# A change to a kernel

A Trainium2 kernel in raw Bass. Each change is traced through the code before it is run; then its result is given, and at the end why.

## The inputs

From the reference program:

~~~python
kernel_name = 'mk_adj_ffn_d2_adj_r2_2837a0'
~~~

The reference program's inputs, by name, type and shape:

~~~text
x: float32 [128, 128, 128]
adj: int32 [128, 128]
L0_gnn_W: float32 [128, 128]
L0_gnn_a: float32 [256, 1]
L0_ffn_Wg: float32 [128, 8]
L0_ffn_bg: float32 [8]
L0_ffn_bias: float32 [8]
L0_ffn_W1: float32 [8, 128, 256]
L0_ffn_b1: float32 [8, 256]
L0_ffn_W2: float32 [8, 256, 128]
L0_ffn_b2: float32 [8, 128]
L1_gnn_W: float32 [4, 128, 32]
L1_gnn_a: float32 [4, 64]
L1_ffn_gate_w: float32 [128, 8]
L1_ffn_gate_b: float32 [8]
L1_ffn_W1: float32 [8, 128, 256]
L1_ffn_b1: float32 [8, 256]
L1_ffn_W2: float32 [8, 256, 128]
L1_ffn_b2: float32 [8, 128]
~~~

## The kernel

This version passes the check below. Parts that the changes do not touch are left out, as marked.

~~~python
from contextlib import ExitStack
import concourse.bass as bass
from concourse import mybir
F32 = mybir.dt.float32
BF16 = mybir.dt.bfloat16
I32 = mybir.dt.int32
U32 = mybir.dt.uint32
ALU = mybir.AluOpType
ACT = mybir.ActivationFunctionType
AX_X = mybir.AxisListType.X
P = 128
QG = 4
TQ = 8
RQ = 4
NE = 8
HID = 256
PAIRS = [(a, b) for a in range(NE) for b in range(a + 1, NE)]
NPAIR = len(PAIRS)
ROW = P + 5
# ... lines 20 to 22 left out
EPS = 1e-5
ALPHA = 0.2
MASKED = -9.0e15
NEVER = -3.0e38
def build_program(nc, x, adj, gnn_w, gnn_a, gate_w, gate_b, w1, b1, w2, b2, consts, out):
    NG = x.shape[0]
    NQ = NG // QG
    NB = NQ // RQ
    RG = QG * RQ
# ... lines 32 to 41 stand in the diff
        def sb(name, shape, dt=F32):
            return ctx.enter_context(nc.sbuf_tensor(name, shape, dt))
        def sem(name):
            return ctx.enter_context(nc.semaphore(name))
        X = sb("X", [P, NG, ROW])
        ident = sb("ident", [P, P])
# ... lines 48 to 53 left out
        W = [sb(f"W{l}", [P, P]) for l in range(2)]
        WT = [sb(f"WT{l}", [P, P]) for l in range(2)]
        A = [sb(f"A{l}", [P, 2, HEADS[l]]) for l in range(2)]
        wa1 = [sb(f"wa1_{l}", [P, HEADS[l], P]) for l in range(2)]
        wa2 = [sb(f"wa2_{l}", [P, HEADS[l], P]) for l in range(2)]
        Wg = [sb(f"Wg{l}", [P, NE]) for l in range(2)]
        gb_in = sb("gb_in", [P, 3, NE])
        gbias = [sb(f"gbias{l}", [P, NE]) for l in range(2)]
# ... lines 62 to 73 stand in the diff
        nmx = two("nmx", [P, 4])
        negm = [sb(f"negm{k}", [P, 4]) for k in range(4)]
        rel = two("rel", [P, 4 * P])
        es = two("es", [P, 4 * P])
        ps = two("ps", [P, 4 * P])
        pT = two("pT", [P, 4 * P])
        rowsum = [sb(f"rowsum{k}", [P, QG * max(HEADS)]) for k in range(4)]
# ... lines 81 to 84 left out
        xn2 = two("xn2", [P, QG, P])
        xn2T = two("xn2T", [P, QG * P])
        lg = sb("lg", [P, RG, NE])
        m1 = sb("m1", [P, RG])
        lm = sb("lm", [P, RG, NE])
        EX = sb("EX", [P, RG, NE])
# ... lines 91 to 96 stand in the diff
        code = sb("code", [P, RG])
        den = sb("den", [P, RG])
        cw = sb("cw", [P, RG, NE])
        cwh = sb("cwh", [P, RG, NE])
        pc = sb("pc", [P, (RG + 1) * NPAIR], BF16)
        slm = sb("slm", [P, RG, NPAIR])
# ... lines 103 to 106 left out
        revidx, pow2, pow2x2 = (cst[:, k * NE:(k + 1) * NE] for k in range(3))
        pairconst, region, grow_region, grow_lower, grow_upper = (
# ... lines 109 to 114 left out
        wpair = sb("wpair", [P, RG, 2])
# ... lines 116 to 133 left out
        ya = two("ya", [P, P])
        yo = [sb(f"yo{k}", [P, P]) for k in range(4)]
        bank = [ctx.enter_context(nc.psum_tensor(f"bank{k}", [P, 512], F32)) for k in range(8)]
        T_, H_, E_, PT_, O_, G_ = bank[0], bank[1], bank[2:4], bank[4], bank[5:7], bank[7]
        XT_, HH_, Y_ = bank[0:2], bank[2:6], bank[6:8]
        consts_in, consts_dve, consts_pool = sem("consts_in"), sem("consts_dve"), sem("consts_pool")
# ... lines 140 to 148 stand in the diff
        pT_done, pT_copied, o_done = sem("pT_done"), sem("pT_copied"), sem("o_done")
        rinv_done, hp_done, mn_done, ex_done = sem("rinv_done"), sem("hp_done"), sem("mn_done"), sem("ex_done")
        pos_added, resid_done = sem("pos_added"), sem("resid_done")
        x2T_done, x2T_copied, logits_done, lg_done = sem("x2T_done"), sem("x2T_copied"), sem("logits_done"), sem("lg_done")
        route, lm_done, EX_done, pc_done = sem("route"), sem("lm_done"), sem("EX_done"), sem("pc_done")
        ranks_done, slots_done, scattered = sem("ranks_done"), sem("slots_done"), sem("scattered")
        plan, tvals_done, tableT_done, table_done = sem("plan"), sem("tvals_done"), sem("tableT_done"), sem("table_done")
        padded, absorbed = sem("padded"), sem("absorbed")
        staged_upper = sem("staged_upper")
        xs_in = [sem(f"xs_in{k}") for k in range(TQ)]
        xsn_done, staged, xsT_done, xsT_copied = sem("xsn_done"), sem("staged"), sem("xsT_done"), sem("xsT_copied")
        hh_done, act_done, y_done, ya_done, yo_done = sem("hh_done"), sem("act_done"), sem("y_done"), sem("ya_done"), sem("yo_done")
        y_out = [sem(f"y_out{k}") for k in range(4)]
        base_reset, placing = sem("base_reset"), sem("placing")
# ... lines 163 to 171 stand in the diff
                step(t, t % RQ, t // RQ)
        def tile_steps(eng, step, tail):
            for t in range(TQ):
                step(t, t % TQ, 0)
            with eng.Fori(1, NT // TQ) as b:
# ... lines 177 to 182 left out
        def there(t, lag, n):
            return not isinstance(t, int) or 0 <= t - lag < n
        def wait(eng, s, value):
            if not isinstance(value, int) or value > 0:
                eng.wait_ge(s, value)
# ... lines 188 to 199 left out
        def graph(q, g, lo, hi):
            if isinstance(q, int):
                return X[:, QG * q + g, lo:hi]
            return X[:, bass.ds(q * QG + g, 1), lo:hi].rearrange("p a d -> p (a d)")
# ... lines 204 to 207 left out
        def each(t, n):
            return t.unsqueeze(2).to_broadcast([P, t.shape[1], n])
        def along(t, k):
            return t.unsqueeze(1).to_broadcast([P, k, t.shape[1]])
# ... lines 212 to 216 left out
        def _(sp):
# ... lines 218 to 238 left out
            for l in range(2):
# ... lines 240 to 258 left out
                sp.wait_ge(table_done, l + 1)
# ... lines 260 to 270 left out
        def _(pool):
# ... lines 272 to 284 left out
            pool.memset(ident[:, :], 0.0).then_inc(consts_pool, 1)
# ... lines 286 to 289 left out
                               pattern=[[-1, P]], channel_multiplier=1)
            pool.affine_select(out=lower[:, :], in_=lower[:, :], compare_op=ALU.is_ge, fill=1.0, base=0,
                               pattern=[[-1, P]], channel_multiplier=1).then_inc(consts_pool, 1)
            def pool_held(s, value):
# ... lines 294 to 339 stand in the diff
                        pool_held(yo_done, NT * l + t + 1)
                        pool.indirect_dma_start(result, bass.IndirectOffsetOnAxis(
                            ap=xs[j][:, ROW - 1:ROW].bitcast(U32), axis=0), yo[j % 4][:, :], None,
                            bounds_check=NG * P - 1, oob_is_err=False).then_inc(y_out[j % 4], 16)
                tile_steps(pool, store_rows, 0)
        @block.tensor
        def _(pe):
            pe.wait_ge(consts_pool, 4)
            pe.wait_ge(consts_in, 16 * N_CONSTS)
            for l in range(2):
                mm = pe.transpose(bank[l][:, 0:P], W[l][:, :], ident[:, :])
            mm.then_inc(setup_pe, 1)
            pe.wait_ge(setup_act, 2)
            for l in range(2):
                for c in range(2):
                    mm = pe.matmul(bank[2 + 2 * l + c][:, 0:HEADS[l] * P], WT[l][:, :], each(A[l][:, c, :], P),
                                   start=True, stop=True)
            mm.then_inc(setup_pe, 1)
            pe.wait_ge(setup_act, 6)
            pe.wait_ge(consts_dve, 3)
            for l in range(2):
                H = HEADS[l]
                hs = P // H
# ... lines 363 to 370 stand in the diff
                    mm.then_inc(xT_done, 1)
                def project(t, j):
                    if not there(t, 1, NQ):
                        return
                    G = l * NQ + t - 1
                    wait(pe, h_copied, G)
                    pe.wait_ge(xT_copied, G + 1)
                    for g in range(QG):
                        mm = pe.matmul(H_[:, g * P:(g + 1) * P], xnT[(j - 1) % 2][:, g * P:(g + 1) * P], W[l][:, :],
                                       start=True, stop=True)
                    mm.then_inc(h_done, 1)
                def scores(t, j, u0):
                    q, ph, u, n, exists = unit(l, t, j, u0, "scores")
# ... lines 384 to 387 left out
                    wait(pe, e_done, n - 1)
                    pe.matmul(e[:, :], identb[:, :], along(maskneg[:, :], 4), start=True, stop=False)
                    if l == 0:
                        pe.matmul(e[:, :], wa2[0][:, 0, :], xT[:, :], start=False, stop=False)
                        for g in range(QG):
                            mm = pe.matmul(e[:, g * P:(g + 1) * P], xT[:, g * P:(g + 1) * P], wa1[0][:, 0, :],
                                           start=False, stop=(g == QG - 1))
                    else:
                        xg = xT[:, u * P:(u + 1) * P]
                        pe.matmul(e[:, :], xg, wa1[1][:, :, :], start=False, stop=False)
                        for h in range(H):
                            mm = pe.matmul(e[:, h * P:(h + 1) * P], wa2[1][:, h, :], xg,
                                           start=False, stop=(h == H - 1))
                    mm.then_inc(s_done, 1)
                def turn(t, j, u0):
                    q, ph, u, n, exists = unit(l, t, j, u0, "turn")
# ... lines 404 to 407 left out
                    for i in range(4):
                        mm = pe.transpose(PT_[:, i * P:(i + 1) * P], ps[k][:, i * P:(i + 1) * P], ident[:, :])
                    mm.then_inc(pT_done, 1)
                def mix(t, j, u0):
                    q, ph, u, n, exists = unit(l, t, j, u0, "mix")
                    if not exists:
                        return
                    G = l * NQ + q
                    k = ph % 2 if l == 0 else u % 2
                    if u == 0:
                        pe.wait_ge(h_copied, G + 1)
                        wait(pe, hp_done, G - 1)
                    pe.wait_ge(pT_copied, n + 1)
                    for i in range(4):
                        p_i = pT[k][:, i * P:(i + 1) * P]
                        if l == 0:
                            c = slice(i * P, (i + 1) * P)
                        else:
                            c = slice(u * P + i * hs, u * P + (i + 1) * hs)
# ... lines 427 to 455 stand in the diff
                        mm = pe.matmul(G_[:, s * NPAIR:width], onesb[:, :], pc[:, 0:width - s * NPAIR],
                                       start=False, stop=(s == RG))
                    mm.then_inc(ranks_done, 1)
                def step(t, j, B):
                    if l == 0:
                        turn(t, j, 0)
                        transposes2(t, j)
                        mix(t, j, 0)
                        transposes(t, j)
                        logits(t, j, B)
                        project(t, j)
                        scores(t, j, 0)
                        ranks(t, j, B)
                    else:
                        for u in range(4):
                            mix(t, j, u)
                            turn(t, j, u)
                            scores(t, j, u)
                            if u == 0:
                                transposes2(t, j)
                            elif u == 1:
                                transposes(t, j)
                                logits(t, j, B)
# ... lines 479 to 485 stand in the diff
                mm.then_inc(tableT_done, 1)
                def tile(t, j, b):
                    T = NT * l + t
                    if there(t, 0, NT):
                        pe.wait_ge(xsn_done, T + 1)
                        pe.transpose(XT_[j % 2][:, 0:P], xsn[j % 4][:, :], ident[:, :]).then_inc(xsT_done, 1)
                    if there(t, 1, NT):
# ... lines 493 to 496 left out
                        for c in range(4):
                            mm = pe.matmul(HH_[k][:, c * P:(c + 1) * P],
                                           wst[k][:, c // 2, (c % 2) * P:(c % 2 + 1) * P], xsT[k % 2][:, :],
                                           start=True, stop=True)
                        mm.then_inc(hh_done, 1)
                    if there(t, 2, NT):
                        k = (j - 2) % 4
                        wait(pe, yo_done, T - 3)
                        pe.wait_ge(act_done, T - 1)
                        for e in range(2):
# ... lines 507 to 509 left out
                            for c in range(2):
                                mm = pe.matmul(y, hh[k % 2][:, 2 * e + c, :],
                                               wst[k][:, e, SECOND + c * P:SECOND + (c + 1) * P],
                                               start=False, stop=(c == 1))
                        mm.then_inc(y_done, 1)
                tile_steps(pe, tile, 2)
        @block.scalar
        def _(act):
# ... lines 518 to 522 left out
            for l in range(2):
                for c, wa in enumerate((wa1, wa2)):
                    act.activation(wa[l][:, :, :].rearrange("p h d -> p (h d)"),
                                   bank[2 + 2 * l + c][:, 0:HEADS[l] * P], ACT.Copy).then_inc(setup_act, 1)
            for l in range(2):
                H = HEADS[l]
                def copy_xT(t, j):
                    if there(t, 1, NQ):
                        act.wait_ge(xT_done, l * NQ + t)
                        act.activation(xnT[(j - 1) % 2][:, :], T_[:, :], ACT.Copy).then_inc(xT_copied, 1)
                def copy_h(t, j):
                    if there(t, 1, NQ):
                        act.wait_ge(h_done, l * NQ + t)
                        act.activation(hsb[(j - 1) % 4][:, :], H_[:, :], ACT.Copy).then_inc(h_copied, 1)
                def rectify(t, j, u0):
                    q, ph, u, n, exists = unit(l, t, j, u0, None)
                    if exists:
                        k = ph % 2 if l == 0 else u % 2
                        act.wait_ge(max_done, n + 1)
                        act.activation(rel[k][:, :], E_[k][:, :], ACT.Relu, scale=1.0 - ALPHA).then_inc(rel_done, 1)
                def exps(t, j, u0):
                    q, ph, u, n, exists = unit(l, t, j, u0, "exps")
                    if exists:
                        k = ph % 2 if l == 0 else u % 2
                        act.wait_ge(e_done, n + 1)
                        for i in range(4):
                            ins = act.activation(ps[k][:, i * P:(i + 1) * P], es[k][:, i * P:(i + 1) * P], ACT.Exp,
                                                 bias=negm[ph if l == 0 else u][:, i:i + 1],
                                                 accum_out=rowsum[ph][:, 4 * u + i:4 * u + i + 1])
                        ins.then_inc(p_done, 1)
                def copy_pT(t, j, u0):
                    q, ph, u, n, exists = unit(l, t, j, u0, "turn")
                    if exists:
                        k = ph % 2 if l == 0 else u % 2
                        act.wait_ge(pT_done, n + 1)
                        act.activation(pT[k][:, :], PT_[:, :], ACT.Copy).then_inc(pT_copied, 1)
                def exp_neg(t, j):
                    if there(t, 4, NQ):
# ... lines 561 to 594 stand in the diff
                            copy_pT(t, j, u)
                            if u == 0:
                                copy_x2T(t, j)
                            elif u == 1:
                                copy_xT(t, j)
                            elif u == 2:
                                exp_neg(t, j)
# ... lines 602 to 608 stand in the diff
                act.wait_ge(scattered, 16 * NG * (l + 1))
                zero_ends(act, range(1, NPAIR, 2))
                func = ACT.Gelu if l else ACT.Relu
                act.wait_ge(experts_in, 16 * 3 * NE * (l + 1))
                act.wait_ge(packed, (l + 1) * PACK_LINKS)
                act.wait_ge(table_done, l + 1)
                def tile(t, j, b):
                    T = NT * l + t
                    if there(t, 0, NT):
                        col = slice(t, t + 1) if isinstance(t, int) else bass.ds(t, 1)
                        expert = act.value_load(table[2:3, col], min_val=0, max_val=NE - 1)
                        act.activation(wst[j % 4][:, 1, :], experts[:, bass.ds(expert, 1), :].rearrange(
                            "p a c -> p (a c)"), ACT.Copy).then_inc(staged_upper, 1)
                        act.wait_ge(xsT_done, T + 1)
                        act.activation(xsT[j % 2][:, :], XT_[j % 2][:, 0:P], ACT.Copy).then_inc(xsT_copied, 1)
                    if there(t, 1, NT):
                        k = (j - 1) % 4
                        act.wait_ge(hh_done, T)
                        for c in range(4):
                            ins = act.activation(hh[k % 2][:, c, :], HH_[k][:, c * P:(c + 1) * P], func,
                                                 bias=wst[k][:, c // 2, HID + c % 2:HID + c % 2 + 1])
                        ins.then_inc(act_done, 1)
# ... lines 631 to 634 left out
        def _(dve):
            def linker(s, before, links):
                done = [0]
                def run(ins):
                    done[0] += 1
                    assert done[0] <= links
                    ins.then_inc(s, 1)
                    dve.wait_ge(s, before + done[0])
                return run
            def held(s, value):
                dve.wait_ge(s, value)
                dve.sem_inc(absorbed, 1)
            dve.wait_ge(consts_in, 16 * N_CONSTS)
            dve.tensor_scalar(maskneg[:, :], adj_i[:, :], 0, MASKED, ALU.is_le, ALU.mult).then_inc(consts_dve, 1)
            dve.tensor_tensor(gbias[0][:, :], gb_in[:, 0, :], gb_in[:, 1, :], ALU.add).then_inc(consts_dve, 1)
            dve.tensor_copy(gbias[1][:, :], gb_in[:, 2, :]).then_inc(consts_dve, 1)
# ... lines 651 to 665 stand in the diff
                    if not exists:
                        return
                    k = ph % 2 if l == 0 else u % 2
                    dve.wait_ge(s_done, n + 1)
                    dve.tensor_reduce(nmx[k][:, :], E_[k][:, :].rearrange("p (b c) -> p b c", b=4), AX_X, ALU.max,
# ... lines 671 to 674 left out
                def leaky(t, j, u0):
                    q, ph, u, n, exists = unit(l, t, j, u0, "leaky")
# ... lines 677 to 680 left out
                    dve.scalar_tensor_tensor(es[k][:, :], E_[k][:, :], ALPHA, rel[k][:, :], ALU.mult,
                                             ALU.add).then_inc(e_done, 1)
                def weigh(t, j):
                    if not there(t, 4, NQ):
                        return
                    G = l * NQ + t - 4
                    k = j % 2
                    dve.wait_ge(o_done, t - 3 if l == 0 else NQ + (t - 3) * QG)
                    dve.reciprocal(rinv[:, 0:QG * H], rowsum[j][:, 0:QG * H]).then_inc(rinv_done, 1)
                    dve.wait_ge(rinv_done, G + 1)
                    dve.tensor_tensor(hp[k][:, :].rearrange("p (b c) -> p b c", b=QG * H),
                                      O_[j % 2][:, :].rearrange("p (b c) -> p b c", b=QG * H),
                                      each(rinv[:, 0:QG * H], P // H), ALU.mult).then_inc(hp_done, 1)
                    dve.wait_ge(hp_done, G + 1)
                    dve.tensor_scalar(mn[k][:, :], hp[k][:, :], 0.0, None, ALU.min).then_inc(mn_done, 1)
                def residual(t, j):
# ... lines 697 to 699 left out
                    G = l * NQ + q
                    k = j % 2
                    h3 = hp[k][:, :].rearrange("p (g d) -> p g d", g=QG)
                    dve.scalar_tensor_tensor(h3, h3, 0.0, xcols(q, 0, P), ALU.max, ALU.add).then_inc(pos_added, 1)
                    dve.wait_ge(pos_added, G + 1)
# ... lines 705 to 768 stand in the diff
                    ranks = G_[:, 0:RG * NPAIR].rearrange("p (g c) -> p g c", g=RG)
                    link(dve.tensor_tensor(slm[:, :, :], ranks, along(base[:, :], RG), ALU.add))
                    link(dve.tensor_tensor(slm[:, :, :], slm[:, :, :],
                                           pc[:, 0:RG * NPAIR].rearrange("p (g c) -> p g c", g=RG), ALU.mult))
                    link(dve.tensor_reduce(slotf[:, :], slm[:, :, :], AX_X, ALU.add))
                    dve.tensor_scalar(of_batch(idx_rows[l], b), slotf[:, :], 1.0, None, ALU.mult)
                    dve.tensor_tensor(base[:, :], base[:, :], G_[:, RG * NPAIR:(RG + 1) * NPAIR],
                                      ALU.add).then_inc(slots_done, 1)
                def step(t, j, B):
                    if l == 0:
                        maxima(t, j, 0)
                        weigh(t, j)
# ... lines 781 to 787 stand in the diff
                        for u in range(4):
                            leaky(t, j, u)
                            maxima(t, j, u)
# ... lines 791 to 798 stand in the diff
                            else:
                                choose(t, j, B)
                link = linker(packed, l * PACK_LINKS, PACK_LINKS)
                dve.wait_ge(b2_in, 16 * (l + 1))
# ... lines 803 to 807 left out
                link(dve.scalar_tensor_tensor(b2_rows[:, :], b2_part[:, 1, :], ident[0:3, 1:2], b2_rows[:, :],
                                            ALU.mult, ALU.add))
                link(dve.scalar_tensor_tensor(experts[0:3, :, LAST:PACK].bitcast(BF16),
                                            b2_part[:, 2, :].rearrange("p (e d) -> p e d", e=NE), ident[0:3, 2:3],
                                            b2_rows[:, :].rearrange("p (e d) -> p e d", e=NE), ALU.mult, ALU.add))
                if l:
# ... lines 814 to 820 stand in the diff
                link(V.tensor_copy(base_i[:, :], base[:, :]))
                link(V.tensor_tensor(cnt[:, :], base[:, :], region, ALU.subtract))
                link(V.tensor_scalar(cnt_i[:, :], cnt[:, :], float(P - 1), None, ALU.add))
                link(V.tensor_scalar(cnt_j[:, :], cnt_i[:, :], P.bit_length() - 1, None, ALU.arith_shift_right))
                link(V.tensor_copy(ntile[:, :], cnt_j[:, :]))
                link(V.tensor_tensor_scan(cum[:, :], ones_pair[:, :], ntile[:, :], 0.0, ALU.mult, ALU.add))
# ... lines 827 to 837 left out
                V.scalar_tensor_tensor(tvals[:, :, 0], tstart[:, :], float(P), tvals[:, :, 0], ALU.mult,
                                       ALU.add).then_inc(tvals_done, 1)
                V.wait_ge(tableT_done, l + 1)
                V.tensor_copy(table[:, :], T_[0:3, 0:TB]).then_inc(table_done, 1)
                V.wait_ge(experts_in, 16 * 3 * NE * (l + 1))
                V.wait_ge(table_done, l + 1)
                def tile(t, j, b):
                    T = NT * l + t
                    if there(t, 0, NT):
# ... lines 847 to 849 left out
                        dve.tensor_scalar(xsn[j % 4][:, :], xs[j][:, 0:P], xs[j][:, P:P + 1], xs[j][:, P + 1:P + 2],
                                          ALU.subtract, ALU.mult).then_inc(xsn_done, 1)
# ... lines 852 to 864 left out
def shape_constants(np, n_graphs):
    cap = n_graphs * P + P
    e = np.arange(NE)
    lo, hi = np.array(PAIRS).T
# ... lines 869 to 895 left out
~~~

## The check

Each version is built for the chip and then run in the instruction-level simulator with its race detector on. The run must end, and the outputs must be finite and agree with the reference within bounds. A version can fail by a data race, a semaphore race, a deadlock, NaN or inf, wrong values, a read of memory that it has not written, or a refusal by the build. The simulator fills memory that was never written with NaN and refuses most reads of bytes that still belong to an earlier tile.

## Change 1, to the kernel above

~~~diff
--- before.py
+++ after.py
@@ -32,10 +32,11 @@
     NT = NG + NPAIR - 1
     CAP = NG * P + P
     HEADS = (1, gnn_w[1].shape[0])
+    MOMENTS = NQ + 5
     N_CONSTS = 7 + len(gate_b) + 2 * HEADS[1]
-    ROUTE_LINKS, PLACE_LINKS, PLAN_LINKS, PACK_LINKS = 23, 3, 21, 8
+    ROUTE_LINKS, PLACE_LINKS, PLAN_LINKS, PACK_LINKS = 24, 3, 21, 8
     TB = 2 * P
-    assert NT <= TB and NB >= 3 and P % HEADS[1] == 0
+    assert NT <= TB and NB >= 4 and P % HEADS[1] == 0
     rows_dram = nc.dram_tensor("rows_by_pair", (NPAIR * CAP + P, ROW), F32).ap()
     between = nc.dram_tensor("between_blocks", (NG, P, P), F32).ap()
     with ExitStack() as ctx:
@@ -62,12 +63,10 @@
         experts = sb("experts", [P, NE, PACK])
         def two(name, shape, dt=F32):
             return [sb(f"{name}{k}", shape, dt) for k in range(2)]
-        mv = two("mv", [P, QG, 2])
-        mv2 = two("mv2", [P, QG, 2])
-        st = two("st", [P, QG, 6])
-        st2 = two("st2", [P, QG, 6])
+        mv = two("mv", [P, 2, QG, 2])
+        st = two("st", [P, 2, QG, 6])
         shift2 = two("shift2", [P, QG])
-        neghalf = sb("neghalf", [P, QG])
+        neghalf = sb("neghalf", [P, 2 * QG])
         xn = two("xn", [P, QG, P])
         xnT = two("xnT", [P, QG * P])
         hsb = [sb(f"hsb{k}", [P, QG * P]) for k in range(4)]
@@ -91,6 +90,7 @@
         eq = sb("eq", [P, RG, NE])
         c1 = sb("c1", [P, RG])
         oh = sb("oh", [P, RG, NE])
+        lgb = sb("lgb", [P, RG, NE])
         l2 = sb("l2", [P, RG, NE])
         sel = sb("sel", [P, RG, NE])
         tmp8 = sb("tmp8", [P, RG, NE])
@@ -140,9 +140,8 @@
         setup_pe, setup_act = sem("setup_pe"), sem("setup_act")
         experts_in, b2_in, packed = sem("experts_in"), sem("b2_in"), sem("packed")
         x_in = [sem(f"x_in{j}") for j in range(RQ)]
-        moments, rstd, xn_ready = sem("moments"), sem("rstd"), sem("xn_ready")
-        moments2, rstd2, xn2_ready = sem("moments2"), sem("rstd2"), sem("xn2_ready")
-        stats_done, stats2_done, eps_added = sem("stats_done"), sem("stats2_done"), sem("eps_added")
+        stats_done, moments, eps_added, rstd = sem("stats_done"), sem("moments"), sem("eps_added"), sem("rstd")
+        xn_ready, xn2_ready, centred2 = sem("xn_ready"), sem("xn2_ready"), sem("centred2")
         xT_done, xT_copied, h_done, h_copied = sem("xT_done"), sem("xT_copied"), sem("h_done"), sem("h_copied")
         s_done, max_done, negm_done = sem("s_done"), sem("max_done"), sem("negm_done")
         rel_done, e_done, p_done = sem("rel_done"), sem("e_done"), sem("p_done")
@@ -163,9 +162,9 @@
         centred, shifted, shift2_done = sem("centred"), sem("shifted"), sem("shift2_done")
         block = ctx.enter_context(nc.Block())
         def attention_steps(eng, step, tail):
-            for t in range(2 * RQ):
+            for t in range(3 * RQ):
                 step(t, t % RQ, t // RQ)
-            with eng.Fori(2, NB) as b:
+            with eng.Fori(3, NB) as b:
                 for j in range(RQ):
                     step(b * RQ + j, j, b)
             for t in range(NQ, NQ + tail):
@@ -294,46 +293,47 @@
                 if not isinstance(value, int) or value > 0:
                     pool.wait_ge(s, value)
                     pool.sem_inc(absorbed, 1)
-            n_eps = [0]
-            def deviations(m, done, ready, n):
-                pool.wait_ge(done, n)
-                pool.tensor_scalar(m[:, :, 1], m[:, :, 1], EPS, None, ALU.add).then_inc(eps_added, 1)
-                n_eps[0] += 1
-                pool.wait_ge(eps_added, n_eps[0])
-                pool.tensor_tensor(m[:, :, 1], m[:, :, 1], neghalf[:, :], ALU.pow).then_inc(ready, 1)
-                pool.wait_ge(ready, n)
-            def normalise(l, q):
+            def deviations(l, t, lo, hi):
+                n = l * MOMENTS + t + 1
+                var = mv[t % 2][:, lo:hi, :, 1].rearrange("p n g -> p (n g)")
+                pool.wait_ge(moments, n)
+                pool.tensor_scalar(var, var, EPS, None, ALU.add).then_inc(eps_added, 1)
+                pool.wait_ge(eps_added, n)
+                pool.tensor_tensor(var, var, neghalf[:, 0:(hi - lo) * QG], ALU.pow).then_inc(rstd, 1)
+                pool.wait_ge(rstd, n)
+            def normalise(n, m, q, xn_, centred_, ready, used):
+                wait(pool, used, n - 2)
+                pool.tensor_tensor(xn_[:, :, :], X[:, QG * q:QG * q + QG, 0:P], each(m[:, :, 0], P),
+                                   ALU.subtract).then_inc(centred_, 1)
+                pool.wait_ge(centred_, n)
+                pool.tensor_tensor(xn_[:, :, :], xn_[:, :, :], each(m[:, :, 1], P), ALU.mult).then_inc(ready, 1)
+            def row_moments(l, q, m):
                 n = l * NQ + q + 1
-                m = mv[q % 2]
-                deviations(m, moments, rstd, n)
-                wait(pool, xT_done, n - 2)
-                pool.tensor_tensor(xn[q % 2][:, :, :], X[:, QG * q:QG * q + QG, 0:P], each(m[:, :, 0], P),
-                                   ALU.subtract).then_inc(centred, 1)
-                pool.wait_ge(centred, n)
-                pool.tensor_tensor(xn[q % 2][:, :, :], xn[q % 2][:, :, :], each(m[:, :, 1], P),
-                                   ALU.mult).then_inc(xn_ready, 1)
-            def row_moments(l, q):
-                n = l * NQ + q + 1
-                m = mv2[q % 2]
-                deviations(m, moments2, rstd2, n)
-                pool.tensor_copy(X[:, QG * q:QG * q + QG, P:P + 2], m[:, :, :])
+                pool.tensor_copy(X[:, QG * q:QG * q + QG, P:P + 2], m)
+                if l:
+                    normalise(n, m, q, xn2[q % 2], centred2, xn2_ready, x2T_done)
+                    return
                 pool.tensor_tensor(shift2[q % 2][:, :], m[:, :, 0], m[:, :, 1], ALU.mult).then_inc(shifted, 1)
                 pool.wait_ge(shifted, n)
                 pool.tensor_scalar(shift2[q % 2][:, :], shift2[q % 2][:, :], -1.0, None,
                                    ALU.mult).then_inc(shift2_done, 1)
             for l in range(2):
-                for t in range(NQ + 4 * RQ):
-                    if t < NQ:
-                        normalise(l, t)
-                    if 0 <= t - 4 < NQ:
-                        row_moments(l, t - 4)
-                    b, part = divmod(t - 12, RQ)
+                for t in range(NQ + 15):
+                    first, second = t < NQ, 0 <= t - 5 < NQ
+                    if first or second:
+                        deviations(l, t, 0 if first else 1, 2 if second else 1)
+                    if first:
+                        normalise(l * NQ + t + 1, mv[t % 2][:, 0, :, :], t, xn[t % 2], centred, xn_ready, xT_done)
+                    if second:
+                        row_moments(l, t - 5, mv[t % 2][:, 1, :, :])
+                    b, part = divmod(t - 15, RQ)
                     if 0 <= b < NB:
                         pool.wait_ge(slots_done, l * NB + b + 1)
                         for n in range(RG * b + QG * part, RG * b + QG * part + QG):
                             pool.indirect_dma_start(rows_dram,
                                                     bass.IndirectOffsetOnAxis(ap=idx_rows[l][:, n:n + 1], axis=0),
                                                     X[:, n, :], None).then_inc(scattered, 16)
+                pool.wait_ge(table_done, l + 1)
                 result = (out if l else between).rearrange("g p d -> (g p) d")
                 def store_rows(t, j, b):
                     if there(t, 0, NT):
@@ -363,8 +363,8 @@
                 def transposes(t, j):
                     if not there(t, 1, NQ):
                         return
-                    if there(t, 5, NQ):
-                        pe.wait_ge(x2T_copied, l * NQ + t - 4)
+                    if there(t, 6, NQ):
+                        pe.wait_ge(x2T_copied, l * NQ + t - 5)
                     pe.wait_ge(xn_ready, l * NQ + t)
                     for g in range(QG):
                         mm = pe.transpose(T_[:, g * P:(g + 1) * P], xn[(j - 1) % 2][:, g, :], ident[:, :])
@@ -427,29 +427,29 @@
                         mm = pe.matmul(O_[ph % 2][:, c], p_i, hsb[ph][:, c], start=True, stop=True)
                     mm.then_inc(o_done, 1)
                 def transposes2(t, j):
-                    if not there(t, 5, NQ):
-                        return
-                    pe.wait_ge(xn2_ready, l * NQ + t - 4)
+                    if not there(t, 6, NQ):
+                        return
+                    pe.wait_ge(xn2_ready, l * NQ + t - 5)
                     for g in range(QG):
-                        mm = pe.transpose(T_[:, g * P:(g + 1) * P], xn2[(j - 5) % 2][:, g, :], ident[:, :])
+                        mm = pe.transpose(T_[:, g * P:(g + 1) * P], xn2[j % 2][:, g, :], ident[:, :])
                     mm.then_inc(x2T_done, 1)
                 def logits(t, j, B):
-                    if not there(t, 5, NQ):
-                        return
-                    G = l * NQ + t - 5
+                    if not there(t, 6, NQ):
+                        return
+                    G = l * NQ + t - 6
                     wait(pe, lg_done, G)
-                    if j == 3 and not (isinstance(t, int) and B < 2):
-                        pe.wait_ge(slots_done, l * NB + B - 1)
+                    if j == 2 and not (isinstance(t, int) and B < 3):
+                        pe.wait_ge(slots_done, l * NB + B - 2)
                     pe.wait_ge(x2T_copied, G + 1)
                     for g in range(QG):
                         mm = pe.matmul(G_[:, 480 + g * NE:480 + (g + 1) * NE],
-                                       xn2T[(j - 5) % 2][:, g * P:(g + 1) * P], Wg[l][:, :], start=True, stop=True)
+                                       xn2T[j % 2][:, g * P:(g + 1) * P], Wg[l][:, :], start=True, stop=True)
                     mm.then_inc(logits_done, 1)
                 def ranks(t, j, B):
-                    if j != 2 or not there(t, 10, NQ):
+                    if j != 1 or not there(t, 13, NQ):
                         return
                     width = (RG + 1) * NPAIR
-                    pe.wait_ge(pc_done, l * NB + B - 1)
+                    pe.wait_ge(pc_done, l * NB + B - 2)
                     pe.wait_ge(lg_done, l * NQ + (min(t - 5, NQ) if isinstance(t, int) else t - 5))
                     pe.matmul(G_[:, 0:width], lower[:, :], pc[:, :], start=True, stop=False)
                     for s in range(1, RG + 1):
@@ -479,7 +479,7 @@
                             elif u == 2:
                                 project(t, j)
                                 ranks(t, j, B)
-                attention_steps(pe, step, 11)
+                attention_steps(pe, step, 10)
                 pe.wait_ge(tvals_done, l + 1)
                 for c in range(2):
                     mm = pe.transpose(T_[0:3, c * P:(c + 1) * P], tvals[:, c, :], ident[:, :])
@@ -561,34 +561,33 @@
                         act.wait_ge(mn_done, l * NQ + t - 3)
                         act.activation(ex[j % 2][:, :], mn[j % 2][:, :], ACT.Exp).then_inc(ex_done, 1)
                 def normalise2(t, j):
-                    if there(t, 5, NQ):
-                        k = (j - 5) % 2
-                        act.wait_ge(shift2_done, l * NQ + t - 4)
+                    if there(t, 6, NQ):
+                        k = j % 2
+                        act.wait_ge(shift2_done, l * NQ + t - 5)
                         for g in range(QG):
-                            ins = act.activation(xn2[k][:, g, :], graph(t - 5, g, 0, P), ACT.Identity,
-                                                 bias=shift2[k][:, g:g + 1], scale=mv2[k][:, g, 1:2])
+                            ins = act.activation(xn2[k][:, g, :], graph(t - 6, g, 0, P), ACT.Identity,
+                                                 bias=shift2[k][:, g:g + 1], scale=mv[1 - k][:, 1, g, 1:2])
                         ins.then_inc(xn2_ready, 1)
                 def copy_x2T(t, j):
-                    if there(t, 5, NQ):
-                        act.wait_ge(x2T_done, l * NQ + t - 4)
-                        act.activation(xn2T[(j - 5) % 2][:, :], T_[:, :], ACT.Copy).then_inc(x2T_copied, 1)
+                    if there(t, 6, NQ):
+                        act.wait_ge(x2T_done, l * NQ + t - 5)
+                        act.activation(xn2T[j % 2][:, :], T_[:, :], ACT.Copy).then_inc(x2T_copied, 1)
                 def exp_logits(t, j, B):
-                    if j == 1 and there(t, 9, NQ):
+                    if j == 3 and there(t, 11, NQ):
                         act.wait_ge(lm_done, l * NB + B - 1)
                         act.activation(EX[:, :, :], lm[:, :, :], ACT.Exp).then_inc(EX_done, 1)
                 def step(t, j, B):
                     if l == 0:
+                        copy_pT(t, j, 0)
                         normalise2(t, j)
-                        copy_pT(t, j, 0)
+                        rectify(t, j, 0)
                         copy_x2T(t, j)
+                        exp_neg(t, j)
                         copy_xT(t, j)
-                        rectify(t, j, 0)
-                        exp_neg(t, j)
                         copy_h(t, j)
                         exps(t, j, 0)
                         exp_logits(t, j, B)
                     else:
-                        normalise2(t, j)
                         for u in range(4):
                             rectify(t, j, u)
                             exps(t, j, u)
@@ -602,7 +601,7 @@
                             else:
                                 copy_h(t, j)
                                 exp_logits(t, j, B)
-                attention_steps(act, step, 10)
+                attention_steps(act, step, 8)
                 if l:
                     act.preload_act_table_set("gelu_and_others")
                 act.wait_ge(plan, (l + 1) * PLAN_LINKS)
@@ -651,15 +650,22 @@
             dve.wait_ge(consts_pool, 4)
             for l in range(2):
                 H = HEADS[l]
-                def first_moments(t, j, B):
-                    if not there(t, 0, NQ):
-                        return
-                    held(x_in[j], (B + (l * NB + 1)) * 16)
-                    for g in range(QG):
-                        dve.bn_stats(st[j % 2][:, g, :], graph(t, g, 0, P)).then_inc(stats_done, 1)
-                    held(stats_done, (l * NQ + t + 1) * QG)
-                    for g in range(QG):
-                        ins = dve.bn_aggr(mv[j % 2][:, g, :], st[j % 2][:, g, :])
+                def norm_moments(t, j, B):
+                    norms = [(0, t)] * there(t, 0, NQ) + [(1, t - 5)] * there(t, 5, NQ)
+                    if not norms:
+                        return
+                    if there(t, 0, NQ):
+                        held(x_in[j], (B + (l * NB + 1)) * 16)
+                    if there(t, 5, NQ):
+                        held(resid_done, l * NQ + t - 4)
+                    for i, q in norms:
+                        for g in range(QG):
+                            ins = dve.bn_stats(st[j % 2][:, i, g, :], graph(q, g, 0, P))
+                    ins.then_inc(stats_done, 1)
+                    held(stats_done, l * MOMENTS + t + 1)
+                    for i, q in norms:
+                        for g in range(QG):
+                            ins = dve.bn_aggr(mv[j % 2][:, i, g, :], st[j % 2][:, i, g, :])
                     ins.then_inc(moments, 1)
                 def maxima(t, j, u0):
                     q, ph, u, n, exists = unit(l, t, j, u0, None)
@@ -705,64 +711,64 @@
                     dve.wait_ge(ex_done, G + 1)
                     dve.scalar_tensor_tensor(xcols(q, 0, P), ex[k][:, :].rearrange("p (g d) -> p g d", g=QG), -1.0,
                                              h3, ALU.add, ALU.add).then_inc(resid_done, 1)
-                    held(resid_done, G + 1)
-                    for g in range(QG):
-                        dve.bn_stats(st2[k][:, g, :], graph(q, g, 0, P)).then_inc(stats2_done, 1)
-                    held(stats2_done, (G + 1) * QG)
-                    for g in range(QG):
-                        ins = dve.bn_aggr(mv2[k][:, g, :], st2[k][:, g, :])
-                    ins.then_inc(moments2, 1)
                 def take_logits(t, j):
-                    if not there(t, 6, NQ):
-                        return
-                    ph = (j - 6) % 4
-                    dve.wait_ge(logits_done, l * NQ + t - 5)
+                    if not there(t, 7, NQ):
+                        return
+                    ph = (j - 7) % 4
+                    dve.wait_ge(logits_done, l * NQ + t - 6)
                     dve.tensor_tensor(lg[:, QG * ph:QG * ph + QG, :],
                                       G_[:, 480:480 + QG * NE].rearrange("p (g e) -> p g e", g=QG),
                                       along(gbias[l][:, :], QG), ALU.add).then_inc(lg_done, 1)
+                def first_of(link, values, peak, onehot):
+                    link(dve.tensor_tensor(eq[:, :, :], values, each(peak, NE), ALU.is_equal))
+                    link(dve.tensor_tensor(eq[:, :, :], eq[:, :, :], along(revidx, RG), ALU.mult))
+                    link(dve.tensor_reduce(c1[:, :], eq[:, :, :], AX_X, ALU.max))
+                    link(dve.tensor_tensor(onehot, eq[:, :, :], each(c1[:, :], NE), ALU.is_equal))
                 def choose(t, j, B):
-                    if j != 1 or not there(t, 9, NQ):
-                        return
-                    b = B - 2
+                    V = dve
+                    back = 2 if j >= 2 else 3
+                    if not there(t, {2: 10, 3: 11, 0: 12, 1: 13}[j], NQ):
+                        return
+                    b = B - back
                     N = l * NB + b
-                    link = linker(route, N * ROUTE_LINKS, ROUTE_LINKS)
-                    V = dve
-                    V.wait_ge(lg_done, (N + 1) * RQ)
-                    link(V.tensor_reduce(m1[:, :], lg[:, :, :], AX_X, ALU.max))
-                    V.tensor_tensor(lm[:, :, :], lg[:, :, :], each(m1[:, :], NE), ALU.subtract).then_inc(lm_done, 1)
-                    def first_of(values, peak, onehot):
-                        link(V.tensor_tensor(eq[:, :, :], values, each(peak, NE), ALU.is_equal))
-                        link(V.tensor_tensor(eq[:, :, :], eq[:, :, :], along(revidx, RG), ALU.mult))
-                        link(V.tensor_reduce(c1[:, :], eq[:, :, :], AX_X, ALU.max))
-                        link(V.tensor_tensor(onehot, eq[:, :, :], each(c1[:, :], NE), ALU.is_equal))
-                    first_of(lg[:, :, :], m1[:, :], oh[:, :, :])
-                    link(V.scalar_tensor_tensor(l2[:, :, :], oh[:, :, :], NEVER, lg[:, :, :], ALU.mult, ALU.add))
-                    link(V.tensor_reduce(m1[:, :], l2[:, :, :], AX_X, ALU.max))
-                    first_of(l2[:, :, :], m1[:, :], sel[:, :, :])
-                    link(V.tensor_tensor(sel[:, :, :], sel[:, :, :], oh[:, :, :], ALU.add))
-                    link(V.tensor_tensor(tmp8[:, :, :], sel[:, :, :], along(pow2, RG), ALU.mult))
-                    link(V.tensor_reduce(code[:, :], tmp8[:, :, :], AX_X, ALU.add))
-                    V.tensor_tensor(pc[:, 0:RG * NPAIR].rearrange("p (g c) -> p g c", g=RG), along(pairconst, RG),
-                                    each(code[:, :], NPAIR), ALU.is_equal).then_inc(pc_done, 1)
-                    V.wait_ge(EX_done, N + 1)
-                    link(V.tensor_tensor(tmp8[:, :, :], sel[:, :, :], EX[:, :, :], ALU.mult))
-                    link(V.tensor_reduce(den[:, :], (EX if l else tmp8)[:, :, :], AX_X, ALU.add))
-                    link(V.reciprocal(den[:, :], den[:, :]))
-                    link(V.tensor_tensor(cw[:, :, :], tmp8[:, :, :], each(den[:, :], NE), ALU.mult))
-                    link(V.tensor_tensor(cwh[:, :, :], along(pow2x2, RG), each(code[:, :], NE), ALU.is_gt))
-                    link(V.tensor_tensor(cwh[:, :, :], cwh[:, :, :], cw[:, :, :], ALU.mult))
-                    link(V.tensor_reduce(wpair[:, :, 1], cwh[:, :, :], AX_X, ALU.add))
-                    link(V.tensor_tensor(cw[:, :, :], cw[:, :, :], cwh[:, :, :], ALU.subtract))
-                    link(V.tensor_reduce(wpair[:, :, 0], cw[:, :, :], AX_X, ALU.add))
-                    V.tensor_scalar(xcols_of_batch(b, P + 2, P + 4), wpair[:, :, :], 1.0, None, ALU.mult)
+                    done = {2: 0, 3: 6, 0: 12, 1: 17}[j]
+                    link = linker(route, N * ROUTE_LINKS + done, ROUTE_LINKS - done)
+                    if j == 2:
+                        V.wait_ge(lg_done, (N + 1) * RQ)
+                        link(V.tensor_scalar(lgb[:, :, :], lg[:, :, :], 1.0, None, ALU.mult))
+                        link(V.tensor_reduce(m1[:, :], lgb[:, :, :], AX_X, ALU.max))
+                        V.tensor_tensor(lm[:, :, :], lgb[:, :, :], each(m1[:, :], NE), ALU.subtract).then_inc(lm_done, 1)
+                        first_of(link, lgb[:, :, :], m1[:, :], oh[:, :, :])
+                    elif j == 3:
+                        link(V.scalar_tensor_tensor(l2[:, :, :], oh[:, :, :], NEVER, lgb[:, :, :], ALU.mult, ALU.add))
+                        link(V.tensor_reduce(m1[:, :], l2[:, :, :], AX_X, ALU.max))
+                        first_of(link, l2[:, :, :], m1[:, :], sel[:, :, :])
+                    elif j == 0:
+                        link(V.tensor_tensor(sel[:, :, :], sel[:, :, :], oh[:, :, :], ALU.add))
+                        link(V.tensor_tensor(tmp8[:, :, :], sel[:, :, :], along(pow2, RG), ALU.mult))
+                        link(V.tensor_reduce(code[:, :], tmp8[:, :, :], AX_X, ALU.add))
+                        V.tensor_tensor(pc[:, 0:RG * NPAIR].rearrange("p (g c) -> p g c", g=RG), along(pairconst, RG),
+                                        each(code[:, :], NPAIR), ALU.is_equal).then_inc(pc_done, 1)
+                        V.wait_ge(EX_done, N + 1)
+                        link(V.tensor_tensor(tmp8[:, :, :], sel[:, :, :], EX[:, :, :], ALU.mult))
+                        link(V.tensor_reduce(den[:, :], (EX if l else tmp8)[:, :, :], AX_X, ALU.add))
+                    else:
+                        link(V.reciprocal(den[:, :], den[:, :]))
+                        link(V.tensor_tensor(cw[:, :, :], tmp8[:, :, :], each(den[:, :], NE), ALU.mult))
+                        link(V.tensor_tensor(cwh[:, :, :], along(pow2x2, RG), each(code[:, :], NE), ALU.is_gt))
+                        link(V.tensor_tensor(cwh[:, :, :], cwh[:, :, :], cw[:, :, :], ALU.mult))
+                        link(V.tensor_reduce(wpair[:, :, 1], cwh[:, :, :], AX_X, ALU.add))
+                        link(V.tensor_tensor(cw[:, :, :], cw[:, :, :], cwh[:, :, :], ALU.subtract))
+                        link(V.tensor_reduce(wpair[:, :, 0], cw[:, :, :], AX_X, ALU.add))
+                        V.tensor_scalar(xcols_of_batch(b, P + 2, P + 4), wpair[:, :, :], 1.0, None, ALU.mult)
                 def xcols_of_batch(b, lo, hi):
                     if isinstance(b, int):
                         return X[:, RG * b:RG * b + RG, lo:hi]
                     return X[:, bass.ds(b * RG, RG), lo:hi]
                 def place(t, j, B):
-                    if j != 3 or not there(t, 11, NQ):
-                        return
-                    b = B - 2
+                    if j != 2 or not there(t, 14, NQ):
+                        return
+                    b = B - 3
                     N = l * NB + b
                     link = linker(placing, N * PLACE_LINKS, PLACE_LINKS)
                     dve.wait_ge(ranks_done, N + 1)
@@ -781,7 +787,7 @@
                         place(t, j, B)
                         take_logits(t, j)
                         leaky(t, j, 0)
-                        first_moments(t, j, B)
+                        norm_moments(t, j, B)
                         residual(t, j)
                         choose(t, j, B)
                     else:
@@ -791,8 +797,8 @@
                             if u == 0:
                                 place(t, j, B)
                                 take_logits(t, j)
+                                norm_moments(t, j, B)
                             elif u == 1:
-                                first_moments(t, j, B)
                                 weigh(t, j)
                             elif u == 2:
                                 residual(t, j)
@@ -814,7 +820,7 @@
                     dve.wait_ge(padded, 16 * (NPAIR + 1))
                 dve.tensor_copy(base[:, :], region).then_inc(base_reset, 1)
                 dve.wait_ge(base_reset, l + 1)
-                attention_steps(dve, step, 12)
+                attention_steps(dve, step, 11)
                 link = linker(plan, l * PLAN_LINKS, PLAN_LINKS)
                 V = dve
                 V.wait_ge(slots_done, (l + 1) * NB)
~~~

### Trace

1. Hunks in order.
 - Constants: `MOMENTS = NQ + 5`; `ROUTE_LINKS` 23 to 24; `NB >= 4`.
 - Buffers: `mv` and `st` gain a norm axis, `mv2`/`st2` go, `neghalf` doubles, `lgb` is new.
 - Semaphores: `moments2`, `rstd2` and `stats2_done` go; `centred2` is new.
 - `attention_steps`: 12 unrolled steps, then `Fori(3, NB)`.
 - Pool: `deviations` handles both norms; layer 1 centres in `normalise`; the second norm is at lag 5, the scatter at lag 15; a `table_done` wait is added.
 - PE: `transposes2` and `logits` move from lag 5 to 6; `ranks` moves from j=2, lag 10 to j=1, lag 13; tail 10.
 - ACT: `normalise2` and `copy_x2T` at lag 6, `exp_logits` at j=3, lag 11, reordered, tail 8.
 - DVE: `norm_moments`; `take_logits` at lag 7; `choose` split over four steps; `place` at j=2, lag 14; tail 11.

2. Space. `lgb` is 16*8*4 = 512 bytes per partition, `neghalf` grows by 16, and `mv`/`st` hold the same bytes as the old pairs. Growth is small.

3. Counts of `moments`. `norm_moments` increments once per step while t < NQ or 0 <= t-5 < NQ, so t = 0..NQ+4, which is NQ+5 = `MOMENTS` per layer. Pool waits for `l * MOMENTS + t + 1`, over the same steps. `stats_done` is now incremented once per step by the last `bn_stats`, and `held(stats_done, l * MOMENTS + t + 1)` matches. The Trainium skill's PSUM page says the VectorE queue is strict FIFO and that an engine-attached increment fires on completion, so the last one is a usable mark. Counts agree.

4. Is `var` a legal merged view? `mv[t % 2][:, lo:hi, :, 1]` has steps 8 and 2 elements over counts up to 2 and 4. 4*2 = 8, so `(n g)` merges to one step. `neghalf[:, 0:(hi - lo) * QG]` is 4 or 8 wide, equal to `var`. Shapes agree; all of it is in SBUF, which Pool can reach.

5. Can `mv[t%2]` be rewritten by DVE at t+2 before its readers finish?
 - For norm 1, ACT reads `mv[1 - k][:, 1, g, 1:2]` at step q+6; the rewrite is at q+7. For l=0, `take_logits(q+7)` precedes `norm_moments` and waits for `logits_done` q+1, which follows `xn2_ready` through PE's `transposes2`, `copy_x2T` and `logits`. Closed.
 - For norm 0, at later steps the same wait covers PE step t+1, whose `transposes` waits for `xn_ready`. For t+2 below 7, `take_logits` does nothing and the order depends on `unit`, whose lines are left out. Not decided here.

6. `choose` links. j=2: copy, reduce and four of `first_of` = 6. j=3: 2+4 = 6, total 12. j=0: 3+2 = 5, total 17. j=1: 7, total 24. The `done` map 0, 6, 12, 17 and `ROUTE_LINKS` 24 agree.
 Batch 0: t=10 (B=2, back 2), t=11, t=12 (B=3, back 3), t=13. At t=10 `lg_done` must be 4; `take_logits(10)` has G=3, precedes `choose`, and gives 4. `lgb` keeps the logits when t=11 overwrites `lg`. `exp_logits` at t=11 waits for `lm_done` B-1 = 1, met at t=10. `choose(12)` waits for `EX_done` 1, for which `exp_logits` itself waits for `lm_done` only. Closed.

7. Bank 7 (`G_`) holds ranks in columns 0..475 (17*28 = 476) and logits in 480..511. PE writes and DVE reads share one bank, so they must be ordered. For the lags: PE `logits(t)` computes G = t-6, waiting for `lg_done` t-6; DVE `take_logits(t)` reads G = t-7 and raises `lg_done` to t-6 (l=0).

8. `ranks` for batch 0 runs at t=13 (j=1, B=3, first trip of the `Fori`). It waits for `pc_done` B-2 = 1, which `choose(12)` gives. Next comes an unchanged line: `pe.wait_ge(lg_done, l * NQ + (min(t - 5, NQ) if isinstance(t, int) else t - 5))`. With t symbolic at 13 the value is 8. Which DVE step makes `lg_done` 8? t-6 = 8 gives t=14. After `take_logits(13)` it is 7.

9. DVE step 14 (j=2, B=3) for l=0 runs `maxima`, `weigh`, `place(t, j, B)`, `take_logits(t, j)`, in that order. `place` is active at j=2 with lag 14, b = 0, and executes `dve.wait_ge(ranks_done, N + 1)`, that is 1. The only printed increment of `ranks_done` is `mm.then_inc(ranks_done, 1)` at the end of `ranks`. So DVE needs `ranks(13)`, while `ranks(13)` needs `lg_done` 8, which comes from `take_logits(14)` behind that `place`. Is there another increment of `lg_done`? The printed one is in `take_logits` only, one per call.

10. Test against the old lags, to see whether step 9 misreads. Old `ranks` at t=10 waited for 5; old `take_logits(10)` had G=4 and gave 5. Old `place` was at t=11, after that. So t-5 matched a lag of 6. The lag is now 7 and the wait was not lowered. Lengths do not rescue it: `NB >= 4` makes NQ at least 16, so count 8 belongs to layer 0 and `there(14, 14, NQ)` holds.

11. Could PE be past that wait by running ahead? `logits(13)` has produced G=7 (count 8), so `logits_done` is 8 and `take_logits(14)` could run, but DVE's program stands at `place`'s wait. PE cannot reach step 14 without `lg_done` 8. The cycle is closed on every schedule.

12. Other places. `logits(14)` waits for `slots_done` B-2 = 1 from `place(14)`; this alone would be consistent. The scatter at Pool t=15+4b needs `slots_done` b+1, from DVE step 14+4b; consistent. `wait(pool, used, n - 2)` guards `xn` and `xn2` reuse.

13. Forecast: layer 0 runs to about step 13, then PE stands at `lg_done` >= 8 and DVE at `ranks_done` >= 1; the other engines drain and stop. The undecided early order of `mv` in step 5 ranks below this, being only possible, while the cycle is certain.

Verdict before the run: it deadlocks (chance of passing: 3 in 100).

### Result

The version deadlocked.

~~~text
DeadlockException: Deadlock detected!
simulate(): machine quiescent with 44 timeline(s) still parked — deadlock:
  core 0 I-10067: parked on SemWait { wait: SyncWait { sync_type: semaphore, id: 146, ant_name: Some("ranks_done"), wait_mode: sem_ge_reg, wait_value: None, wait_reg: Some("DVE_tmp_9898") }, receive_overhead_ns: 7 }
  core 0 I-1597: parked on SemWait { wait: SyncWait { sync_type: semaphore, id: 113, ant_name: Some("moments"), wait_mode: sem_ge_imm, wait_value: Some(15), wait_reg: None }, receive_overhead_ns: 35 }
  core 0 I-192: parked on SemWait { wait: SyncWait { sync_type: semaphore, id: 149, ant_name: Some("plan"), wait_mode: sem_ge_imm, wait_value: Some(21), wait_reg: None }, receive_overhead_ns: 0 }
  core 0 I-3916: parked on SemWait { wait: SyncWait { sync_type: semaphore, id: 141, ant_name: Some("lg_done"), wait_mode: sem_ge_reg, wait_value: None, wait_reg: Some("PE_tmp_3829") }, receive_overhead_ns: 29 }
[cut]
~~~

## Trying a fix

Steps 8 to 11 found this fault: the message parks a `PE_tmp` wait on `lg_done` and a `DVE_tmp` wait on `ranks_done`. The repair lowers the count in `ranks` by one, to the lag that `take_logits` now has; the `moments` wait for 15 follows from the stalled DVE.

~~~diff
--- before.py
+++ after.py
@@ -451,5 +451,5 @@
                     width = (RG + 1) * NPAIR
                     pe.wait_ge(pc_done, l * NB + B - 2)
-                    pe.wait_ge(lg_done, l * NQ + (min(t - 5, NQ) if isinstance(t, int) else t - 5))
+                    pe.wait_ge(lg_done, l * NQ + (min(t - 6, NQ) if isinstance(t, int) else t - 6))
                     pe.matmul(G_[:, 0:width], lower[:, :], pc[:, :], start=True, stop=False)
                     for s in range(1, RG + 1):
~~~

`ranks(13)` now needs `lg_done` 7, given by `take_logits(13)`, so `place(14)` gets its count. Logits 7 are read only after that `place`, so the DVE read stays ordered behind the bank 7 matmuls. In the tail `NQ` still caps the count. No count or space is added. The risk is a second fault hidden so far: the early reuse of `mv` left open in step 5, or the layer boundary in left-out lines. Chance of passing: 82 in 100.

The patched version deadlocked.

~~~text
DeadlockException: Deadlock detected!
simulate(): machine quiescent with 61 timeline(s) still parked — deadlock:
  core 0 I-11477: parked on SemWait { wait: SyncWait { sync_type: semaphore, id: 126, ant_name: Some("rel_done"), wait_mode: sem_ge_imm, wait_value: Some(50), wait_reg: None }, receive_overhead_ns: 7 }
  core 0 I-11479: parked on DeviceAcquire { device: Engine { engine: DVE, component: WAIT_STAGE }, role: OTHER, parts: DeviceParts { mask: 65535, mode: 0 } }
  core 0 I-11481: parked on DeviceAcquire { device: Engine { engine: DVE, component: WAIT_STAGE }, role: OTHER, parts: DeviceParts { mask: 65535, mode: 0 } }
  core 0 I-11482: parked on DeviceAcquire { device: Engine { engine: DVE, component: WAIT_STAGE }, role: OTHER, parts: DeviceParts { mask: 65535, mode: 0 } }
[cut]
~~~

### A second try, on top of the first

The first fault is gone; another that it hid now shows. The message parks DVE on `rel_done` 50, an immediate count, and is cut after DVE lines. Likely it is layer 1, whose `rectify(t, j, 1)` stands behind `copy_x2T` in ACT's step. That copy needs `transposes2` on PE, whose first call, at t=6, waits for `xn2_ready` `NQ + 1` from Pool. Change 1 made Pool run `normalise` with `centred2` and n = `l * NQ + q + 1`. In layer 0 `row_moments` never touches `centred2`, so for q=0 Pool raises it to 1 and then waits for `NQ + 1`. The wait must count layer 1's calls only, while `xn2_ready` and `x2T_done`, raised in both layers, keep n. An offset for this wait supplies that. `centred` rises in both layers and `shifted` serves layer 0 only, so both agree.

~~~diff
--- before.py
+++ after.py
@@ -302,9 +302,9 @@
                 pool.tensor_tensor(var, var, neghalf[:, 0:(hi - lo) * QG], ALU.pow).then_inc(rstd, 1)
                 pool.wait_ge(rstd, n)
-            def normalise(n, m, q, xn_, centred_, ready, used):
+            def normalise(n, m, q, xn_, centred_, ready, used, before=0):
                 wait(pool, used, n - 2)
                 pool.tensor_tensor(xn_[:, :, :], X[:, QG * q:QG * q + QG, 0:P], each(m[:, :, 0], P),
                                    ALU.subtract).then_inc(centred_, 1)
-                pool.wait_ge(centred_, n)
+                pool.wait_ge(centred_, n - before)
                 pool.tensor_tensor(xn_[:, :, :], xn_[:, :, :], each(m[:, :, 1], P), ALU.mult).then_inc(ready, 1)
             def row_moments(l, q, m):
@@ -312,5 +312,5 @@
                 pool.tensor_copy(X[:, QG * q:QG * q + QG, P:P + 2], m)
                 if l:
-                    normalise(n, m, q, xn2[q % 2], centred2, xn2_ready, x2T_done)
+                    normalise(n, m, q, xn2[q % 2], centred2, xn2_ready, x2T_done, l * NQ)
                     return
                 pool.tensor_tensor(shift2[q % 2][:, :], m[:, :, 0], m[:, :, 1], ALU.mult).then_inc(shifted, 1)
~~~

For layer 1 the wait on `centred2` becomes q + 1, equal to the increments made so far, so Pool reaches the multiply and raises `xn2_ready` to `NQ + q + 1`. The first norm keeps offset 0. Layer 0's `xn2_ready` increments on ACT come before the `table_done` wait on Pool. Layer 1's later steps have not run, so a further race or value fault may be hidden; the printed counts agree, which makes a pass likely. Chance of passing: 86 in 100.

The patched version passed the check.

The pass confirms both count corrections together; step 5's early `mv` order, resting on left-out lines, passed untouched, and the patched version was not run on a chip. The patch cures both faults and adds no order: each edit lowers a wait to a count that its producer reaches. No part of the change is given up. Passing `q + 1` in the `row_moments` call would also mend the `centred2` wait. It would lower the `x2T_done` wait in `normalise` to counts that layer 0 has already reached, so the reuse of `xn2` would then rest on other waits; that form was not run.

## Why change 1 failed

The rule comes from the code: a wait ends only if its count can be reached by increments that do not stand behind the waiter. Before the change `take_logits` had lag 6, so `t - 5` was met. Layer 1's second norm ran through `shifted` and `shift2_done`, raised in both layers, so `l * NQ` belonged in those counts. A chip would hang too: the Trainium skill's "Debugging Trainium Hangs" names unsatisfiable semaphore waits as a cause.

The trace in hindsight. The forecast was right. Steps 8 and 9 decided it, and step 11 rightly held that no schedule escapes. The first patched run bore out the cause: with that one count lowered, the run went past this cycle.

Step 5 left the early `mv` order open. Neither patch touches it, and the patched version passed.

Step 12 looked at `normalise` only for buffer reuse and missed the wait on `centred2`, whose count carried layer 0's offset although layer 0 never raises it. The first run could not show this, since layer 0 stopped first. The second run met it, though its printed lines name only `rel_done`; the chain from there to `centred2` was read from the code, and the pass after that one further edit bears it out.

To carry over. When a software pipeline stage is moved to another lag, recompute every wait, on any engine, that counts the increments of that stage, and check that the call giving that count does not stand behind a wait on the waiter. A semaphore raised in only one layer needs a count without the other layer's offset.
